# A change to a kernel

A Trainium2 kernel in raw Bass. Each change is traced through the code before it is run; then its result is given, and at the end why.

## The inputs

The reference program's inputs, by name, type and shape:

~~~text
x: float32 [8, 512, 512]
ctx_1024: float32 [8, 120, 512]
L0_xattn_Wk: float32 [512, 512]
L0_xattn_Wv: float32 [512, 512]
L0_xattn_bv: float32 [512]
L0_xattn_Wq: float32 [512, 512]
L0_xattn_bq: float32 [512]
L0_xattn_Wo: float32 [512, 512]
L0_xattn_bo: float32 [512]
L0_ffn_Wg: float32 [512, 8]
L0_ffn_bg: float32 [8]
L0_ffn_W1: float32 [8, 512, 512]
L0_ffn_b1: float32 [8, 512]
L0_ffn_W2: float32 [8, 512, 512]
L0_ffn_b2: float32 [8, 512]
~~~

## The kernel

This version passes the check below. Parts that the changes do not touch are left out, as marked.

~~~python
import concourse.bass as bass
from concourse import mybir
from contextlib import ExitStack
F32 = mybir.dt.float32
F16 = mybir.dt.float16
I32 = mybir.dt.int32
ALU = mybir.AluOpType
ACT = mybir.ActivationFunctionType
AX = mybir.AxisListType
P = 128
D = 512
C = D // P
B = 8
S = 512
K = 120
E = 8
T = B * S
EM = E + 1
EPS = 1e-5
SCALE = float(D) ** -0.5
NT = T // P
U = 8
G = 4
NTURN = NT // U
ROW = D + 4
# ... lines 26 to 28 left out
R = 8
# ... lines 30 to 37 left out
BIAS_LO = 32
# ... lines 39 to 48 left out
NW = 2 * C
WSCALE = 64.0
NEARLY = E - 2
GAP = 2
M = 2
NM = 4
# ... lines 55 to 63 left out
    def __init__(self, sem, base=0):
        self.sem, self.base, self.n = sem, base, 0
# ... lines 66 to 100 left out
def build(nc, x, ctx_in, Wk, Wv, bv, Wq, bq, Wo, bo, Wg, bg, W1, b1, W2, b2, out):
# ... lines 102 to 106 left out
    with ctx:
        def sb(name, shape, dt=F32):
            return ctx.enter_context(nc.sbuf_tensor(name, shape, dt))
        def sem(name):
            return ctx.enter_context(nc.semaphore(name))
        wall = sb("expert_weights", [P, (E * NW + GAP) * D])
        w_split = wall[:, :].bitcast(F16)
        w_of = wall[:, GAP * D:].rearrange("p (e m n) -> p e m n", e=E, m=2)
        kv = sb("keys_values_then_rows_b2", [P, 2 * B * D + R * ROW - R * D])
        kvb = kv[:, 0:2 * B * D].rearrange("p (b m n) -> p b m n", b=B, m=2)
        work = sb("work", [P, U * ROW + 4 * D])
        bias_area = sb("key_bias_split_then_geluT", [P, B * P])
        bias_rows = bias_area[0:BIAS_LO + 1, 0:B * P // 2].bitcast(F16)
        val_gate = sb("value_gate_columns", [K, B * EM])
        split_area = sb("key_bias_then_xn2", [P, B * P])
        key_bias = split_area[0:1 + EM, :]
        b_stage = bias_area[0:BIAS_ROWS, 0:D]
        b_split = sb("b2_split", [BIAS_ROWS, D], F16)
        b1_cols = sb("b1_columns", [P, E, C])
        expert_hot = sb("expert_rows_one_hot", [BIAS_ROWS, E], F16)
        ident = sb("identity", [P, P])
        ones_f = sb("ones_f32", [P, P])
        ones_h = sb("ones_f16", [P, P], F16)
        before = sb("strictly_before", [P, P], F16)
        wg_sb = sb("gate_weights", [P, C, E])
        bg_bc = sb("gate_bias", [P, E])
        wg_mid = sb("gate_weights_centred", [P, C, EM])
        vg_bias = sb("value_gate_bias", [P, EM])
        base_row = sb("expert_base_rows", [P, E])
        first_pick = sb("first_pick_rank", [P, E])
# ... lines 137 to 142 stand in the diff
        stats = sb("stats", [P, U, 6])
        mv1 = sb("mean_var_x", [P, NT, 2])
        sum_sq = sb("square_sums_x1", [P, U])
        squares = sb("squares_unused", [P, D], mybir.dt.bfloat16)
        ve1 = sb("var_eps_x", [P, NT])
        ve2 = sb("var_eps_x1", [P, U])
# ... lines 149 to 156 left out
        za = sb("gate_and_mean_from_x", [P, NT * EM])
        z = sb("gate_and_mean", [P, U, EM])
# ... lines 159 to 162 left out
        pick = sb("expert_one_hot", [P, G, E], F16)
        picks = sb("group_picks", [P, E], F16)
        seen = sb("picks_seen", [P, 2, E], F16)
# ... lines 166 to 176 left out
        early_v = sb("early_table_scratch", [P, NE * E + 2 * NE])
        rows = work[:, 0:U * ROW].rearrange("p (u r) -> p u r", u=U)
        rest = U * ROW
        xn = work[:, rest:rest + D]
        xnT = [work[:, rest + D * n:rest + D * (n + 1)].rearrange("p (c t) -> p c t", c=C) for n in (1, 2)]
        prob = [work[:, rest + 3 * D + P * n:rest + 3 * D + P * n + K] for n in range(2)]
# ... lines 183 to 190 stand in the diff
        xm = w_of[:, NEARLY - 2, :, :].rearrange("p m n -> p (m n)").rearrange("p (u n) -> p u n", u=M * NM)
        xs = w_of[:, E - 1, :, :].rearrange("p m n -> p (m n)").rearrange("p (u n) -> p u n", u=U)
        wk_sb, wq_sb = (w_of[:, 7, m, :].rearrange("p (c n) -> p c n", c=C) for m in range(2))
        wv_sb, wo_sb = (w_of[:, 5, m, :].rearrange("p (c n) -> p c n", c=C) for m in range(2))
        ov = w_of[:, 7, 1, :].bitcast(F16).rearrange("p (h c n) -> p h c n", h=2, c=C)
        ctxT = w_of[:, 6, :, :].rearrange("p m n -> p (m n)")[:, 0:C * B * K].bitcast(F16)\
            .rearrange("p (h c s) -> p h c s", h=2, c=C)
        rrow = [kv[:, ROW * r:ROW * (r + 1)] for r in range(R)]
# ... lines 199 to 201 left out
        xn2_in = [work[:, rest:rest + D], split_area[:, D:2 * D]]
        xn2_turned = split_area[:, 0:D]
        hid = [work[:, rest + D:rest + 2 * D], work[:, D:2 * D]]
        hid_early = kv[:, b2_at + 4 * D:b2_at + 5 * D]
        hid_turned = [work[:, rest + 3 * D:rest + 4 * D], work[:, 2 * D:3 * D]]
        hid_turned_early = kv[:, b2_at + 5 * D:b2_at + 6 * D]
        hid_in = [work[:, rest + 2 * D:rest + 3 * D], work[:, 0:D]]
        hid_in_early = kv[:, b2_at + 3 * D:b2_at + 4 * D]
        x2T = [w_split[:, E * NW * 2 * D + 2 * D * n:E * NW * 2 * D + 2 * D * (n + 1)].rearrange("p (k t) -> p k t", t=P)
               for n in range(2)]
        gelT = [bias_area[:, D * n:D * (n + 1)].bitcast(F16).rearrange("p (k t) -> p k t", t=P) for n in range(2)]
        xn_of = [xn, split_area[:, D:2 * D]]
        xn2_early = [kv[:, b2_at + D * n:b2_at + D * (n + 1)] for n in range(2)]
        ge_at = b2_at + 2 * D
        ge = kv[:, ge_at:ge_at + NJL * E].rearrange("p (j e) -> p j e", j=NJL)
        tv = kv[:, ge_at + NJL * E:ge_at + NJL * (E + 4)].rearrange("p (v j) -> p v j", v=4)
# ... lines 218 to 225 left out
        def hid_in_of(t):
            return hid_in_early if t.half and isinstance(t.j, int) and t.j < NE - 3 else hid_in[t.half]
        bank = [ctx.enter_context(nc.psum_tensor(f"bank{n}", [P, D], F32)) for n in range(8)]
        ranks = bank[1][:, 0:G * E]
        early_ends = bank[1][:, P:P + E]
        ends = bank[1][:, 0:E]
# ... lines 232 to 237 stand in the diff
        high_done = sem("weights_hi_done")
        low_done = sem("weights_lo_done")
        pool_split = sem("weights_split_by_pool")
        b1_in = sem("b1_loaded")
        b_in = sem("b2_loaded")
        b_high = sem("b2_hi_done")
# ... lines 244 to 249 left out
        dve_seq = sem("vector_sequence")
        pool_waits = sem("pool_waits_passed")
        sp_waits = sem("sync_waits_passed")
        pre_mm = sem("preparation_products")
        pre_act = sem("preparation_copies_act")
        rows_split = sem("row_weights_split_parts")
        bias_parts = sem("key_bias_split_parts")
        pre_dve = sem("preparation_copies_dve")
        xg_in = [sem(f"x_group_loaded_{g}") for g in range(NM)]
# ... lines 259 to 308 left out
            else:
                eng.wait_ge(low_done, shared(n) + 1)
        jobs = []
        def job(eng, count=1):
            jobs.extend([eng] * count)
            return len(jobs) - count
# ... lines 315 to 333 stand in the diff
        def copied(eng, n):
            if jobs[n] != "both":
                eng.wait_ge(pre_act if jobs[n] == "act" else pre_dve, copies(jobs[n], n))
            else:
                eng.wait_ge(pre_dve, copies("dve", n))
        def each_step(eng, step, first, end, head=None):
# ... lines 340 to 350 left out
        def _(sp):
            def chunked(w):
                return w.rearrange("(c p) n -> p c n", p=P)
            def load_expert(e, loaded):
                for m, w in enumerate((W1, W2)):
                    sp.dma_start(wall[:, bass.ds((e * NW + m * C + GAP) * D, C * D)].rearrange("p (c n) -> p c n", c=C),
                                 w[bass.ds(e, 1)].rearrange("e (p c) n -> p (e c) n", c=C)).then_inc(loaded, 16)
            for c in range(C):
                sp.dma_start(wk_sb[:, c, :], chunked(Wk)[:, c, :]).then_inc(wkq_in[c], 16)
                sp.dma_start(wq_sb[:, c, :], chunked(Wq)[:, c, :]).then_inc(wkq_in[c], 16)
            def load_group(n):
                g = n % NM
# ... lines 363 to 380 stand in the diff
            def load_x(t, u):
                need(sp, x1_done, 2 * t - 2 * U + 2)
                sp.dma_start(xs[:, u, :], x_rows[bass.ds(t * P, P), :]).then_inc(x_in[u], 16)
            for u in range(U):
                if u == C:
                    load_expert(NEARLY - 1, w_early[NEARLY - 1])
                    sp.wait_ge(pre_mm, NJOBS)
                    sp.wait_ge(pre_dve, copies("dve"))
                    sp.wait_ge(bias_parts, 2)
# ... lines 390 to 392 left out
            load_expert(E - 2, w_late)
# ... lines 394 to 472 left out
        def _(pool):
            seq = Count(pool_seq)
            def link(ins):
                seq.inc(ins)
                pool.wait_ge(pool_seq, seq.value)
# ... lines 478 to 480 left out
            nc.gpsimd.memset(key_bias, 0.0).then_inc(consts, 1)
            nc.gpsimd.memset(bias_rows, 0.0).then_inc(consts, 1)
# ... lines 483 to 505 left out
            nc.gpsimd.memset(wg_mid[:, :, E], -1.0 / D).then_inc(consts, 1)
# ... lines 507 to 511 left out
            def split(n):
                pool.wait_ge(w_early[n // NW], 32)
                if n >= GAP:
                    split_by(pool, n - GAP)
                src = wall[:, (n + GAP) * D:(n + GAP + 1) * D]
                hi, lo = (w_split[:, n * 2 * D + D * h:n * 2 * D + D * (h + 1)] for h in range(2))
# ... lines 518 to 523 stand in the diff
            link(nc.gpsimd.tensor_scalar(ve1[:, :], mv1[:, :, 1], EPS, 1.0, ALU.add, ALU.mult))
            link(nc.gpsimd.tensor_tensor(rstd1[:, :], ve1[:, :], half[:, :], ALU.pow))
            link(nc.gpsimd.tensor_scalar(negm1[:, :], mv1[:, :, 0], -1.0, 0.0, ALU.mult, ALU.add))
            nc.gpsimd.tensor_scalar(za[:, :].rearrange("p (t e) -> p t e", t=NT)[:, :, E], negm1[:, :], 1.0, 0.0, ALU.mult,
                                    ALU.add).then_inc(scal1, 1)
            nc.gpsimd.tensor_tensor(nmr1[:, :], negm1[:, :], rstd1[:, :], ALU.mult).then_inc(scal1, 1)
            nc.gpsimd.tensor_tensor(std1[:, :], ve1[:, :], rstd1[:, :], ALU.mult).then_inc(scal1, 1)
            for e in range(E + 1):
                pool.dma_start(routed[SPAN * e:SPAN * e + P, :], pad_row).then_inc(pad_out, 16)
            pool.wait_ge(pre_mm, NJOBS)
            pool.wait_ge(pre_dve, copies("dve"))
            link(nc.gpsimd.iota(ids, pattern=[[P, U]], base=0, channel_multiplier=1))
            def scale(c, n, g):
                gs = slice(G * g, G * (g + 1))
                wait_apart(pool, stats2, G * n + G, pool_waits)
                c.inc(nc.gpsimd.tensor_scalar(ve2[:, gs], sum_sq[:, gs], 1.0 / D, EPS, ALU.mult, ALU.add))
# ... lines 540 to 542 left out
                c.inc(nc.gpsimd.tensor_scalar(rows[:, gs, D], z[:, gs, E], -1.0, 0.0, ALU.mult, ALU.add))
                c.inc(nc.gpsimd.tensor_scalar(negm2[:, gs], z[:, gs, E], 1.0, 0.0, ALU.mult, ALU.add))
                c.inc(nc.gpsimd.tensor_tensor(zs[:, :, :], z[:, gs, 0:E],
                                              rows[:, gs, D + 1].unsqueeze(2).to_broadcast([P, G, E]), ALU.mult))
                wait_apart(pool, pool_seq, c.value, pool_waits)
                nc.gpsimd.tensor_tensor(zl[:, :, :], zs[:, :, :], bg_bc[:, :].unsqueeze(1).to_broadcast([P, G, E]),
                                        ALU.add).then_inc(scal2, 1)
# ... lines 550 to 565 left out
            pool.wait_ge(ld["bg"], 16)
# ... lines 567 to 572 left out
            def residual(t):
# ... lines 574 to 583 left out
                nc.gpsimd.tensor_tensor(row[:, 0:D], row[:, 0:D], kv[:, bass.ds(ex + b2_at, D)],
                                        ALU.add).then_inc(res_ready, 1)
# ... lines 586 to 611 left out
        def _(act):
            chunk_rows = "(c p) -> c p"
            act.dma_start(brow12[0:C, :], bq.rearrange(chunk_rows, p=P)).then_inc(ld["bias"], 16)
            act.dma_start(brow12[C:2 * C, :], bv.rearrange(chunk_rows, p=P)).then_inc(ld["bias"], 16)
            act.dma_start(brow12[2 * C:3 * C, :], bo.rearrange(chunk_rows, p=P)).then_inc(ld["bias"], 16)
            act.dma_start(wg_sb[:, :, :], Wg.rearrange("(c p) e -> p c e", p=P)).then_inc(ld["wg"], 16)
            act.dma_start(b1_cols[:, :, :], b1.rearrange("e (p c) -> p e c", c=C)).then_inc(b1_in, 16)
            def copy(n, dst, src, scale=1.0):
                assert jobs[n] in ("act", "both")
                act.wait_ge(pre_mm, n + 1)
                nc.scalar.activation(dst, src, ACT.Copy, scale=scale).then_inc(pre_act, 1)
            def high(n):
                if n >= GAP:
# ... lines 625 to 664 stand in the diff
                copy(n, key_bias.rearrange("o (b k) -> o b k", b=B)[:, 4 * h:4 * h + 4, 0:K],
                     bank[n % 8][0:1 + EM, 0:4 * K].rearrange("p (b k) -> p b k", b=4), 1.0 / WSCALE)
            act.wait_ge(pre_act, copies("act", J_KB + 1))
            nc.scalar.activation(bias_rows[0:1, :], key_bias[0:1, :], ACT.Copy).then_inc(bias_parts, 1)
            def high_of(e):
                act.wait_ge(w_early[e], 32)
                for n in range(e * NW, (e + 1) * NW):
                    high(n)
            high_of(NEARLY - 3)
            high_of(NEARLY - 2)
            def normalise(t, j, turn):
                last = isinstance(t, int) and t >= NT - U
                act.wait_ge(x_last_in[j] if last else x_in[j], 16 if last else turn * 16 + 16)
                need(act, tx_done, t - 1)
                src = xs2[j] if last else xs[:, j, :]
                nc.scalar.activation(xn_of[t % 2], src, ACT.Identity, bias=nmr1[:, bass.ds(t, 1)],
                                     scale=rstd1[:, bass.ds(t, 1)]).then_inc(xn_ready, 1)
            def xT(t, j):
                act.wait_ge(tx_done, t + 1)
                need(act, s_done, t - 1)
                nc.scalar.activation(xnT[j % 2], bank[0][:, :].rearrange("p (c t) -> p c t", c=C),
                                     ACT.Copy).then_inc(xT_done, 1)
# ... lines 687 to 709 left out
            act.wait_ge(pre_mm, J_VG + 1)
            act.wait_ge(bias_parts, 2)
            step(-1, U - 1, -1)
            high_of(NEARLY - 1)
            act.wait_ge(pre_mm, NJOBS)
            for k in range(0, NT):
                step(k, k % U, k // U)
                for n in HIGH_AT.get(k, ()):
                    if n == NEARLY * NW:
                        act.wait_ge(w_late, 32)
                    if n >= (E - 1) * NW:
                        act.wait_ge(w_last[n % NW], 16)
                    high(n)
            def x2_high(t):
                act.wait_ge(x2t_done, t.j + 1)
                if isinstance(t.j, int) and t.j < 2:
                    act.wait_ge(low_done, shared(E * NW - 1 + t.j))
                need(act, h_done, t.j - 1)
                nc.scalar.activation(x2T[t.half][:, 0:C, :], xn2_turned.rearrange("p (c t) -> p c t", c=C),
                                     ACT.Copy).then_inc(x2h_done, 1)
            def copy_hidden(t):
# ... lines 731 to 734 left out
                nc.scalar.activation(hid_of(t), bank[UP_BANK[t.half]][:, :], ACT.Copy, scale=1.0 / WSCALE).then_inc(hc_done, 1)
# ... lines 736 to 743 left out
            def g_high(t):
                act.wait_ge(g_done, C * t.j + C)
                need(act, y_done, t.j - 1)
                nc.scalar.activation(gelT[t.half][:, 0:C, :], hid_turned_of(t).rearrange("p (c t) -> p c t", c=C),
                                     ACT.Copy).then_inc(gh_done, 1)
            def copy_bias(n):
                act.wait_ge(bc_mm, n + 1)
                nc.scalar.activation(kv[:, b2_at + D * n:b2_at + D * (n + 1)], bank[SPREAD_BANK[n % 3]][:, :], ACT.Copy,
                                     scale=1.0 / WSCALE).then_inc(bc_done, 1)
# ... lines 753 to 788 left out
        def _(dve):
            seq = Count(dve_seq)
            def link(ins):
                seq.inc(ins)
                dve.wait_ge(dve_seq, seq.value)
            def ready(n):
                assert jobs[n] == "dve"
                dve.wait_ge(pre_mm, n + 1)
            def low_part(n, a, src, scale=1.0):
                assert jobs[n] == "both"
                dve.wait_ge(pre_act, copies("act", n))
                nc.vector.scalar_tensor_tensor(a[1], src, scale, a[0], ALU.mult, ALU.subtract).then_inc(pre_dve, 1)
            def moments_of_x(n):
                dve.wait_ge(xg_in[n % NM], 16 * (n // NM + 1))
                for u in range(M):
                    seq.inc(nc.vector.bn_stats(stats[:, u, :], xm[:, M * (n % NM) + u, :]))
                dve.wait_ge(dve_seq, seq.value)
# ... lines 806 to 814 stand in the diff
            dve.wait_ge(pre_dve, copies("dve", J_BIAS))
            n = J_GSUM
            ready(n)
# ... lines 818 to 827 stand in the diff
                                               WSCALE, w_split[:, bass.ds(n * 2 * D, D)], ALU.mult,
# ... lines 829 to 874 stand in the diff
            dve.wait_ge(scal1, 3)
            def pick_experts(c, n, g):
                def link(ins):
                    c.inc(ins)
                    dve.wait_ge(dve_seq, c.value)
                def over_e(a):
                    return a.unsqueeze(2).to_broadcast([P, G, E])
                def over_t(a):
                    return a.unsqueeze(1).to_broadcast([P, G, E])
# ... lines 884 to 886 left out
                link(nc.vector.tensor_tensor(zt[:, :, :], zt[:, :, :], over_t(first_pick[:, :]), ALU.mult))
# ... lines 888 to 890 left out
            def place(c, n, g):
                gs = slice(G * g, G * (g + 1))
                def link(ins):
                    c.inc(ins)
                    dve.wait_ge(dve_seq, c.value)
# ... lines 896 to 898 left out
                with nc.allow_low_precision(reason="row numbers and counts below 64 are exact"):
                    nc.vector.tensor_reduce(slot_i[:, gs], zt[:, :, :], AX.X, ALU.add).then_inc(slotted, 1)
# ... lines 901 to 903 left out
            def read_scores(t, j):
                dve.wait_ge(s_done, t + 1)
                nc.vector.tensor_scalar(za[:, bass.ds(t * EM, E)], bank[2 + j % 2][:, K:P], std1[:, bass.ds(t, 1)], None,
                                        ALU.mult).then_inc(s_read, 1)
                nc.vector.tensor_reduce(negmax[:, j:j + 1], bank[2 + j % 2][:, 0:K], AX.X, ALU.max,
                                        negate=True).then_inc(s_read, 1)
            def pT(t, j):
                dve.wait_ge(pt_done, t + 1)
                need(dve, pv_done, t - 1)
                nc.vector.tensor_copy(probT[j % 2], bank[4 + j % 2][0:K, 0:P]).then_inc(pT_done, 1)
            def mixed(c, t, j, turn):
                dve.wait_ge(exp_done, t + 1)
                c.inc(nc.vector.reciprocal(rinv[:, j:j + 1], rowsum[:, j:j + 1]))
                dve.wait_ge(dve_seq, c.value)
                dve.wait_ge(pv_done, t + 1)
                nc.vector.scalar_tensor_tensor(z[:, j, :], bank[4 + j % 2][:, P:P + EM], rinv[:, j:j + 1],
                                               za[:, bass.ds(t * EM, EM)], ALU.mult, ALU.add).then_inc(x1_done, 1)
                need(dve, sent[j], 16 * turn)
                x_of = xs2[j] if isinstance(t, int) and t >= NT - U else xs[:, j, :]
                nc.vector.scalar_tensor_tensor(rows[:, j, 0:D], bank[6 + j % 2][:, :], rinv[:, j:j + 1],
                                               x_of, ALU.mult, ALU.add).then_inc(x1_done, 1)
# ... lines 925 to 943 left out
            def x2_low(t):
                dve.wait_ge(x2h_done, t.j + 1)
                nc.vector.tensor_tensor(x2T[t.half][:, C:2 * C, :], xn2_turned.rearrange("p (c t) -> p c t", c=C),
                                        x2T[t.half][:, 0:C, :], ALU.subtract).then_inc(x2l_done, 1)
# ... lines 948 to 963 left out
            def early_table():
# ... lines 965 to 973 left out
                nc.vector.scalar_tensor_tensor(table[:, 0, 0:NE], jota[:, 0:NE], float(P), tv_e[:, 1, :], ALU.mult,
                                               ALU.add).then_inc(early_tabled, 1)
                nc.vector.tensor_scalar(table[:, 1, 0:NE], tv_e[:, 0, :], float(E - 1), float(NW * 2 * D), ALU.min,
                                        ALU.mult).then_inc(early_tabled, 1)
                nc.vector.tensor_scalar(early_ex[:, :], tv_e[:, 0, :], float(E - 1), 1.0, ALU.min,
                                        ALU.mult).then_inc(early_tabled, 1)
                nc.vector.tensor_scalar(table[:, 3, 0:NE], tv_e[:, 0, :], float(E - 1), float(C), ALU.min,
                                        ALU.mult).then_inc(early_tabled, 1)
# ... lines 982 to 1009 left out
            def g_low(t):
                dve.wait_ge(gh_done, t.j + 1)
                nc.vector.tensor_tensor(gelT[t.half][:, C:2 * C, :], hid_turned_of(t).rearrange("p (c t) -> p c t", c=C),
                                        gelT[t.half][:, 0:C, :], ALU.subtract).then_inc(gl_done, 1)
            def finish(t):
                dve.wait_ge(y_done, t.j + 1)
                dve.wait_ge(res_ready, t.j + 1)
                nc.vector.scalar_tensor_tensor(rrow[t.buf][:, 0:D], bank[DOWN_BANK[t.half]][:, :], 1.0 / WSCALE,
                                               rrow[t.buf][:, 0:D], ALU.mult, ALU.add).then_inc(out_done, 1)
# ... lines 1019 to 1062 left out
            nc.vector.scalar_tensor_tensor(table[:, 0, NE:NJ], tv[:, 1, :], float(DUMMY), tv[:, 2, :], ALU.add,
                                           ALU.add).then_inc(tabled, 1)
            for n, width in ((1, NW * 2 * D), (2, D), (3, C)):
                nc.vector.tensor_scalar(table[:, n, NE:NJ], tv[:, 0, :], float(E - 1), float(width), ALU.min,
                                        ALU.mult).then_inc(tabled, 1)
# ... lines 1068 to 1078 left out
            each_step(dve, step, 5, NJ + 4)
        @block.tensor
        def _(pe):
            mm = nc.tensor.matmul
            PARTS = ((0, 0), (0, 1), (1, 0))
            def free(n):
# ... lines 1085 to 1096 stand in the diff
            nc.tensor.transpose(bank[n % 8][:, 0:3 * C], brow12[:, :], ident[0:3 * C, 0:3 * C]).then_inc(pre_mm, 1)
            pe.wait_ge(ld["wg"], 16)
            n = J_GSUM
# ... lines 1100 to 1113 stand in the diff
                if b % 4 == 0:
                    pe.wait_ge(ctx_half[b // 4], 16)
                for c in range(C):
# ... lines 1117 to 1129 stand in the diff
            free(J_WOG)
            bq_cols = [bcol[:, e:e + 1] for e in range(C)]
            wg_cols = [wg_mid[:, e, :] for e in range(C)]
            for k in range(C):
# ... lines 1134 to 1179 stand in the diff
                n = J_KB + h
                free(n)
                for k in range(C):
                    for u, v in PARTS:
                        last = mm(bank[n % 8][0:1 + EM, 0:4 * K], row_split[:, u, k, :],
# ... lines 1185 to 1208 stand in the diff
            def transpose_x(t, j):
                pe.wait_ge(xn_ready, t + 1)
                need(pe, xT_done, t)
                for c in range(C):
                    last = nc.tensor.transpose(bank[0][:, P * c:P * (c + 1)], xn_of[t % 2][:, P * c:P * (c + 1)],
                                               ident[:, :])
                last.then_inc(tx_done, 1)
            def scores(t, j, b):
                pe.wait_ge(xT_done, t + 1)
                for c in range(C):
                    mm(bank[2 + j % 2][:, 0:P], xnT[j % 2][:, c, :], kv[:, bass.ds(b * (2 * D) + c * P, P)],
                       start=(c == 0), stop=False)
                mm(bank[2 + j % 2][:, 0:P], ones_h[0:BIAS_LO + 1, :], bias_rows[:, bass.ds(b * P, P)],
                   start=False, stop=True).then_inc(s_done, 1)
            def transpose_p(t, j):
                pe.wait_ge(exp_done, t + 1)
                need(pe, x1_done, 2 * t - 3)
                nc.tensor.transpose(bank[4 + j % 2][0:K, 0:P], prob[j % 2], ident[:, :]).then_inc(pt_done, 1)
            def mix(t, j, b):
                pe.wait_ge(pT_done, t + 1)
                need(pe, x1_done, 2 * t - 2)
                mm(bank[4 + j % 2][:, P:P + EM], probT[j % 2], val_gate[:, bass.ds(b * EM, EM)], start=True, stop=True)
# ... lines 1231 to 1264 left out
            def product(o, a, first, begun=False):
# ... lines 1266 to 1269 left out
                for c in range(C):
                    last = mm(o, a[:, C + c, :], w_split[:, bass.ds(first + 2 * c * D, D)], start=False, stop=(c == C - 1))
# ... lines 1272 to 1312 left out
            pe.wait_ge(low_done, shared(E * NW))
# ... lines 1314 to 1327 left out
            mm(ends, ones_h[:, :], seen[:, 0, :], start=True, stop=True).then_inc(counted, 1)
# ... lines 1329 to 1375 left out
~~~

## The check

Each version is built for the chip and then run in the instruction-level simulator with its race detector on. The run must end, and the outputs must be finite and agree with the reference within bounds. A version can fail by a data race, a semaphore race, a deadlock, NaN or inf, wrong values, a read of memory that it has not written, or a refusal by the build. The simulator fills memory that was never written with NaN and refuses most reads of bytes that still belong to an earlier tile.

## Change 1, to the kernel above

~~~diff
--- before.py
+++ after.py
@@ -137,6 +137,7 @@
         half = sb("minus_half", [P, NT])
         brow12 = sb("bias_rows", [3 * C, P])
         bcol = sb("bias_columns", [P, 3 * C])
+        bv_split = sb("value_bias_split", [P, 2, C], F16)
         wo_gate = sb("wo_gate", [P, C, EM])
         row_weights = sb("row_weights", [P, C, 1 + EM])
         row_split = sb("row_weights_split", [P, 2, C, 1 + EM], F16)
@@ -183,8 +184,9 @@
         probT = [work[0:K, rest + 3 * D + 2 * P + P * n:rest + 3 * D + 2 * P + P * (n + 1)] for n in range(2)]
         ctx_nat = work[:, 0:B * D].rearrange("p (b n) -> p b n", b=B)
         kq = work[:, rest:rest + C * D].bitcast(F16).rearrange("p (h c n) -> p h c n", h=2, c=C)
-        woT = kvb[:, 0:C, 1, :]
-        bv_bc, bo_cb = (work[:, C * D + D * n:C * D + D * (n + 1)].rearrange("p (c t) -> p c t", c=C) for n in range(2))
+        wk_split, wq_split = (w_of[:, 1, m, :].bitcast(F16).rearrange("p (h c n) -> p h c n", h=2, c=C) for m in range(2))
+        wv_split = work[:, 0:C * D].bitcast(F16).rearrange("p (h c n) -> p h c n", h=2, c=C)
+        woT = kv[:, 0:2 * C * D].bitcast(F16).rearrange("p (c m h n) -> p m h c n", c=C, m=2, h=2)[:, 1]
         val_bias = work[:, C * D + 2 * D:C * D + 3 * D]
         bo_bc = kvb[:, B - 2, 1, :]
         pad_row = kv[:, (2 * B - 1) * D:(2 * B - 1) * D + ROW]
@@ -232,6 +234,10 @@
         ld = {n: sem(f"loaded_{n}") for n in ("wv", "wo", "wg", "bias", "bo", "bg")}
         ctx_half = [sem(f"ctx_half_{h}_loaded") for h in range(2)]
         wkq_in = [sem(f"wk_wq_chunk_{c}_loaded") for c in range(C)]
+        wkq_high = sem("wk_wq_hi_done")
+        wkq_low = sem("wk_wq_lo_done")
+        wv_parts = sem("wv_chunks_split")
+        bv_parts = sem("value_bias_split_parts")
         w_early = [sem(f"expert_{e}_loaded") for e in range(NEARLY)]
         w_late = sem("expert_6_loaded")
         w_last = [sem(f"last_expert_chunk_{n}_loaded") for n in range(NW)]
@@ -315,19 +321,19 @@
         J_KQ = job("both", C)
         J_BIAS = job("dve")
         J_GSUM = job("dve")
-        J_WOT = job("act", C)
         J_CTX = job("both", B)
+        J_WOT = job("both", C)
+        J_KEYS = job("act", 2 * C)
         J_OV = job("both", C)
         J_U = job("act")
         J_WOG = job("act")
-        J_KEYS = [job("act") for _ in range(C)]
+        J_VB = job("dve")
         J_WVG = job("act")
-        J_KEYS += [job("act") for _ in range(C)]
-        J_VB = job("dve")
         J_VGB = job("dve")
         J_KB = job("act", 2)
+        J_VAL = [job("dve")]
         J_VG = job("dve")
-        J_VAL = job("dve", B)
+        J_VAL += [job("dve") for _ in range(B - 1)]
         NJOBS = len(jobs)
         def copies(who, n=NJOBS - 1):
             return sum(1 for w in jobs[:n + 1] if w in (who, "both"))
@@ -363,18 +369,19 @@
                 need(sp, stats1, M * (n - NM + 1))
                 sp.dma_start(xm[:, M * g:M * (g + 1), :],
                              x_rows[P * M * n:P * M * (n + 1), :].rearrange("(t p) d -> p t d", p=P)).then_inc(xg_in[g], 16)
-            sp.dma_start(wo_sb, chunked(Wo)).then_inc(ld["wo"], 16)
             for h in range(2):
                 sp.dma_start(ctx_nat[0:K, 4 * h:4 * h + 4, :],
                              ctx_in[4 * h:4 * h + 4].rearrange("b k d -> k b d")).then_inc(ctx_half[h], 16)
+            sp.dma_start(wo_sb, chunked(Wo)).then_inc(ld["wo"], 16)
             sp.dma_start(wv_sb, chunked(Wv)).then_inc(ld["wv"], 16)
             for n in range(NM):
                 load_group(n)
+            load_expert(0, w_early[0])
             for n in range(NM, NT // M):
-                if n % NM == 0 and n // NM <= NEARLY - 2:
-                    load_expert(n // NM - 1, w_early[n // NM - 1])
                 load_group(n)
-            load_expert(3, w_early[3])
+            sp.wait_ge(pre_mm, J_KQ + C)
+            for e in range(1, NEARLY - 2):
+                load_expert(e, w_early[e])
             sp.wait_ge(stats1, NT)
             load_expert(NEARLY - 2, w_early[NEARLY - 2])
             sp.wait_ge(pre_mm, J_WVG + 1)
@@ -518,6 +525,13 @@
                 link(nc.gpsimd.tensor_scalar(src, src, WSCALE, 1.0, ALU.mult, ALU.mult))
                 link(nc.gpsimd.tensor_scalar(hi, src, 1.0, 0.0, ALU.mult, ALU.add))
                 nc.gpsimd.tensor_tensor(lo, src, hi, ALU.subtract).then_inc(pool_split, 1)
+            pool.wait_ge(ld["wv"], 16)
+            pool.wait_ge(pre_mm, J_CTX + B)
+            for e in range(C):
+                link(nc.gpsimd.tensor_scalar(wv_sb[:, e, :], wv_sb[:, e, :], WSCALE, 1.0, ALU.mult, ALU.mult))
+                link(nc.gpsimd.tensor_scalar(wv_split[:, 0, e, :], wv_sb[:, e, :], 1.0, 0.0, ALU.mult, ALU.add))
+                nc.gpsimd.tensor_tensor(wv_split[:, 1, e, :], wv_sb[:, e, :], wv_split[:, 0, e, :], ALU.subtract)\
+                    .then_inc(wv_parts, 1)
             for n in POOL_UNITS:
                 split(n)
             pool.wait_ge(stats1, NT)
@@ -625,40 +639,46 @@
                     split_by(act, n - GAP)
                 nc.scalar.activation(w_split[:, bass.ds(n * 2 * D, D)], wall[:, bass.ds((n + GAP) * D, D)],
                                      ACT.Copy, scale=WSCALE).then_inc(high_done, 1)
+            for c in range(C):
+                act.wait_ge(wkq_in[c], 32)
+                for part, w in ((wk_split, wk_sb), (wq_split, wq_sb)):
+                    nc.scalar.activation(part[:, 0, c, :], w[:, c, :], ACT.Copy, scale=WSCALE).then_inc(wkq_high, 1)
             for k in range(C):
                 n = J_KQ + k
-                copy(n, kq[:, 0, k, :], bank[n % 8][:, :], WSCALE)
-            for k in range(C):
-                n = J_WOT + k
-                copy(n, woT[:, k, :], bank[n % 8][:, :])
+                copy(n, kq[:, 0, k, :], bank[n % 8][:, :], 1.0 / WSCALE)
             for b in range(B):
                 n = J_CTX + b
                 copy(n, ctxT[:, 0, :, K * b:K * (b + 1)], bank[n % 8][:, 0:C * K].rearrange("p (c s) -> p c s", c=C))
+            for k in range(C):
+                n = J_WOT + k
+                copy(n, woT[:, 0, k, :], bank[n % 8][:, :], WSCALE)
             act.dma_start(bo_bc, bo.partition_broadcast(P)).then_inc(ld["bo"], 16)
             act.dma_start(bg_bc[:, :], bg.partition_broadcast(P)).then_inc(ld["bg"], 16)
+            for m in range(2 * C):
+                n = J_KEYS + m
+                h, c = m // C, m % C
+                dst = kvb[:, 4 * h:4 * h + 4, 0, P * c:P * c + K]
+                copy(n, dst, bank[n % 8][:, 0:4 * K].rearrange("p (b k) -> p b k", b=4), SCALE / WSCALE)
             for k in range(C):
                 n = J_OV + k
-                copy(n, ov[:, 0, k, :], bank[n % 8][:, :], WSCALE)
-                if k == C - 1:
-                    n = J_U
-                    copy(n, row_weights[:, :, 0], bank[n % 8][:, 0:C], SCALE)
-                    n = J_WOG
-                    copy(n, wo_gate[:, :, :], bank[n % 8][:, 0:C * EM].rearrange("p (c e) -> p c e", c=C))
-            for m in range(2 * C):
-                if m == C:
-                    n = J_WVG
-                    copy(n, row_weights[:, :, 1:1 + EM], bank[n % 8][:, 0:C * EM].rearrange("p (c e) -> p c e", c=C))
-                    act.wait_ge(pre_act, copies("act", J_WVG))
-                    nc.scalar.activation(row_split[:, 0, :, :], row_weights[:, :, :], ACT.Copy, scale=WSCALE)\
-                        .then_inc(rows_split, 1)
-                n = J_KEYS[m]
-                c, h = m // 2, m % 2
-                dst = kvb[:, 4 * h:4 * h + 4, 0, P * c:P * c + K]
-                copy(n, dst, bank[n % 8][:, 0:4 * K].rearrange("p (b k) -> p b k", b=4), SCALE / WSCALE)
-                if m % C == 0:
-                    act.wait_ge(w_early[1 + m // C], 32)
-                for q in range(2):
-                    high(NW + 2 * m + q)
+                copy(n, ov[:, 0, k, :], bank[n % 8][:, :], 1.0 / WSCALE)
+                if k == 1:
+                    act.wait_ge(w_early[1], 32)
+                    for m in range(C):
+                        high(NW + m)
+            n = J_U
+            copy(n, row_weights[:, :, 0], bank[n % 8][:, 0:C], SCALE)
+            n = J_WOG
+            copy(n, wo_gate[:, :, :], bank[n % 8][:, 0:C * EM].rearrange("p (c e) -> p c e", c=C))
+            for m in range(C, NW):
+                high(NW + m)
+            n = J_WVG
+            copy(n, row_weights[:, :, 1:1 + EM], bank[n % 8][:, 0:C * EM].rearrange("p (c e) -> p c e", c=C), 1.0 / WSCALE)
+            act.wait_ge(pre_act, copies("act", J_WVG))
+            nc.scalar.activation(row_split[:, 0, :, :], row_weights[:, :, :], ACT.Copy, scale=WSCALE).then_inc(rows_split, 1)
+            act.wait_ge(w_early[2], 32)
+            for m in range(NW):
+                high(2 * NW + m)
             act.wait_ge(consts, NCONST)
             for h in range(2):
                 n = J_KB + h
@@ -806,9 +826,14 @@
                 for u in range(M):
                     nc.vector.bn_aggr(mv1[:, M * n + u, :], stats[:, u, :]).then_inc(stats1, 1)
                 dve.wait_ge(stats1, M * (n + 1))
+            for c in range(C):
+                for m, (part, w) in enumerate(((wk_split, wk_sb), (wq_split, wq_sb))):
+                    dve.wait_ge(wkq_high, 2 * c + m + 1)
+                    nc.vector.scalar_tensor_tensor(part[:, 1, c, :], w[:, c, :], WSCALE, part[:, 0, c, :], ALU.mult,
+                                                   ALU.subtract).then_inc(wkq_low, 1)
             for k in range(C):
                 n = J_KQ + k
-                low_part(n, [kq[:, h, k, :] for h in range(2)], bank[n % 8][:, :], WSCALE)
+                low_part(n, [kq[:, h, k, :] for h in range(2)], bank[n % 8][:, :], 1.0 / WSCALE)
             n = J_BIAS
             ready(n)
             nc.vector.tensor_copy(bcol[:, :], bank[n % 8][:, 0:3 * C]).then_inc(pre_dve, 1)
@@ -818,10 +843,17 @@
             dve.wait_ge(ld["wg"], 16)
             nc.vector.scalar_tensor_tensor(wg_mid[:, :, 0:E], bank[n % 8][:, 0:E].unsqueeze(1).to_broadcast([P, C, E]),
                                            -1.0 / D, wg_sb[:, :, :], ALU.mult, ALU.add).then_inc(pre_dve, 1)
+            nc.vector.tensor_scalar(bv_split[:, 0, :], bcol[:, C:2 * C], WSCALE, None, ALU.mult).then_inc(bv_parts, 1)
+            dve.wait_ge(bv_parts, 1)
+            nc.vector.scalar_tensor_tensor(bv_split[:, 1, :], bcol[:, C:2 * C], WSCALE, bv_split[:, 0, :], ALU.mult,
+                                           ALU.subtract).then_inc(bv_parts, 1)
             for b in range(B):
                 n = J_CTX + b
                 low_part(n, [ctxT[:, h, :, K * b:K * (b + 1)] for h in range(2)],
                      bank[n % 8][:, 0:C * K].rearrange("p (c s) -> p c s", c=C))
+            for k in range(C):
+                n = J_WOT + k
+                low_part(n, [woT[:, h, k, :] for h in range(2)], bank[n % 8][:, :], WSCALE)
             def low(n):
                 dve.wait_ge(high_done, shared(n) + 1)
                 nc.vector.scalar_tensor_tensor(w_split[:, bass.ds(n * 2 * D + D, D)], wall[:, bass.ds((n + GAP) * D, D)],
@@ -829,46 +861,50 @@
                                                ALU.subtract).then_inc(low_done, 1)
             for n in range(0, NT // M):
                 moments_of_x(n)
-                if n == 3:
-                    dve.wait_ge(pre_mm, J_CTX + B)
-                    link(nc.vector.tensor_copy(bv_bc, bcol[:, C:2 * C].unsqueeze(2).to_broadcast([P, C, P])))
-                    link(nc.vector.tensor_copy(bo_cb, bcol[:, 2 * C:3 * C].unsqueeze(2).to_broadcast([P, C, P])))
-                if 3 <= n < 3 + C:
-                    k = n - 3
-                    low_part(J_OV + k, [ov[:, h, k, :] for h in range(2)], bank[(J_OV + k) % 8][:, :], WSCALE)
-            for n in range(NW, 3 * NW):
-                low(n)
-                if n == NW + 9:
-                    dve.wait_ge(rows_split, 1)
-                    nc.vector.scalar_tensor_tensor(row_split[:, 1, :, :], row_weights[:, :, :], WSCALE,
-                                                   row_split[:, 0, :, :], ALU.mult, ALU.subtract)\
-                        .then_inc(rows_split, 1)
+            def ov_low(k):
+                low_part(J_OV + k, [ov[:, h, k, :] for h in range(2)], bank[(J_OV + k) % 8][:, :], 1.0 / WSCALE)
+            ov_low(0)
+            ov_low(1)
+            for m in range(C):
+                low(NW + m)
+            ov_low(2)
+            ov_low(3)
+            for m in range(C, NW):
+                low(NW + m)
+            n = J_VB
+            ready(n)
+            dve.wait_ge(ld["bo"], 16)
+            nc.vector.scalar_tensor_tensor(val_bias, bank[n % 8][:, :], 1.0 / (WSCALE * WSCALE), bo_bc, ALU.mult, ALU.add)\
+                .then_inc(pre_dve, 1)
+            dve.wait_ge(rows_split, 1)
+            nc.vector.scalar_tensor_tensor(row_split[:, 1, :, :], row_weights[:, :, :], WSCALE, row_split[:, 0, :, :],
+                                           ALU.mult, ALU.subtract).then_inc(rows_split, 1)
             for c in range(C):
                 link(nc.vector.tensor_copy(kvb[:, :, 0, P * c + K:P * (c + 1)],
                                            wg_mid[:, c:c + 1, 0:E].to_broadcast([P, B, E])))
-            n = J_VB
-            ready(n)
-            dve.wait_ge(ld["bo"], 16)
-            nc.vector.tensor_tensor(val_bias, bank[n % 8][:, :], bo_bc, ALU.add).then_inc(pre_dve, 1)
             n = J_VGB
             ready(n)
             nc.vector.tensor_copy(vg_bias[:, :], bank[n % 8][:, 0:EM]).then_inc(pre_dve, 1)
             dve.wait_ge(pre_dve, copies("dve", J_VGB))
-            n = J_VG
-            ready(n)
-            nc.vector.tensor_tensor(val_gate[:, :].rearrange("p (b e) -> p b e", b=B),
-                                    bank[n % 8][0:K, 0:B * (1 + EM)].rearrange("p (b e) -> p b e", b=B)[:, :, 1:1 + EM],
-                                    vg_bias[0:K, :].unsqueeze(1).to_broadcast([K, B, EM]), ALU.add).then_inc(pre_dve, 1)
-            dve.wait_ge(bias_parts, 1)
-            nc.vector.tensor_tensor(bias_rows[BIAS_LO:BIAS_LO + 1, :], key_bias[0:1, :], bias_rows[0:1, :], ALU.subtract)\
-                .then_inc(bias_parts, 1)
+            for m in range(NW):
+                low(2 * NW + m)
             for b in range(B):
-                n = J_VAL + b
+                n = J_VAL[b]
                 ready(n)
                 if b == B - 1:
                     dve.wait_ge(pad_out, 16 * (E + 1))
                 nc.vector.scalar_tensor_tensor(kvb[0:K, b, 1, :], bank[n % 8][0:K, :], 1.0 / WSCALE,
                                                val_bias[0:K, :], ALU.mult, ALU.add).then_inc(pre_dve, 1)
+                if b == 0:
+                    n = J_VG
+                    ready(n)
+                    nc.vector.tensor_tensor(val_gate[:, :].rearrange("p (b e) -> p b e", b=B),
+                                            bank[n % 8][0:K, 0:B * (1 + EM)].rearrange("p (b e) -> p b e", b=B)[:, :, 1:1 + EM],
+                                            vg_bias[0:K, :].unsqueeze(1).to_broadcast([K, B, EM]), ALU.add)\
+                        .then_inc(pre_dve, 1)
+                    dve.wait_ge(bias_parts, 1)
+                    nc.vector.tensor_tensor(bias_rows[BIAS_LO:BIAS_LO + 1, :], key_bias[0:1, :], bias_rows[0:1, :],
+                                            ALU.subtract).then_inc(bias_parts, 1)
                 for m in range(3):
                     low((NEARLY - 3) * NW + 3 * b + m)
             dve.wait_ge(ld["bg"], 16)
@@ -1085,12 +1121,15 @@
                 if n >= 8:
                     copied(pe, n - 8)
             for e in range(C):
-                pe.wait_ge(wkq_in[e], 32)
-                for k in range(C):
-                    last = mm(bank[(J_KQ + k) % 8][:, :], wk_sb[:, e, P * k:P * (k + 1)], wq_sb[:, e, :],
-                              start=(e == 0), stop=(e == C - 1))
-                    if e == C - 1:
-                        last.then_inc(pre_mm, 1)
+                pe.wait_ge(wkq_high, 2 * e + 2)
+                for u, v in ((0, 0), (1, 0), (0, 1)):
+                    if u + v:
+                        pe.wait_ge(wkq_low, 2 * e + 1 + v)
+                    for k in range(C):
+                        last = mm(bank[(J_KQ + k) % 8][:, :], wk_split[:, u, e, P * k:P * (k + 1)], wq_split[:, v, e, :],
+                                  start=(e == 0 and u + v == 0), stop=(e == C - 1 and v == 1))
+                        if e == C - 1 and v == 1:
+                            last.then_inc(pre_mm, 1)
             pe.wait_ge(consts, NCONST)
             pe.wait_ge(ld["bias"], 48)
             n = J_BIAS
@@ -1100,14 +1139,6 @@
             for e in range(C):
                 last = mm(bank[n % 8][:, 0:E], ones_f[:, :], wg_sb[:, e, :], start=(e == 0), stop=(e == C - 1))
             last.then_inc(pre_mm, 1)
-            pe.wait_ge(ld["wo"], 16)
-            for k in range(C):
-                n = J_WOT + k
-                free(n)
-                for c in range(C):
-                    last = nc.tensor.transpose(bank[n % 8][:, P * c:P * (c + 1)], wo_sb[:, c, P * k:P * (k + 1)],
-                                               ident[:, :])
-                last.then_inc(pre_mm, 1)
             for b in range(B):
                 n = J_CTX + b
                 free(n)
@@ -1117,13 +1148,35 @@
                     last = nc.tensor.transpose(bank[n % 8][:, K * c:K * (c + 1)], ctx_nat[0:K, b, P * c:P * (c + 1)],
                                                ident[0:K, 0:K])
                 last.then_inc(pre_mm, 1)
+            pe.wait_ge(ld["wo"], 16)
+            for k in range(C):
+                n = J_WOT + k
+                free(n)
+                for c in range(C):
+                    last = nc.tensor.transpose(bank[n % 8][:, P * c:P * (c + 1)], wo_sb[:, c, P * k:P * (k + 1)],
+                                               ident[:, :])
+                last.then_inc(pre_mm, 1)
             def small(n, i, w, cols, width):
                 k, e = i // C, i % C
                 return mm(bank[n % 8][:, width * k:width * (k + 1)], w[:, e, P * k:P * (k + 1)], cols[e],
                           start=(e == 0), stop=(e == C - 1))
-            pe.wait_ge(ld["wv"], 16)
+            for k in range(C):
+                copied(pe, J_KQ + k)
+            for h in range(2):
+                for b in range(4 * h, 4 * h + 4):
+                    copied(pe, J_CTX + b)
+                for c in range(C):
+                    n = J_KEYS + C * h + c
+                    free(n)
+                    for k in range(C):
+                        for u, v in PARTS:
+                            last = mm(bank[n % 8][:, 0:4 * K], kq[:, u, k, P * c:P * (c + 1)],
+                                      ctxT[:, v, k, 4 * K * h:4 * K * (h + 1)],
+                                      start=(k == 0 and u + v == 0), stop=(k == C - 1 and u == 1))
+                    last.then_inc(pre_mm, 1)
             for k in range(C):
                 copied(pe, J_WOT + k)
+            pe.wait_ge(wv_parts, C)
             copied(pe, J_BIAS)
             copied(pe, J_GSUM)
             free(J_U)
@@ -1134,46 +1187,37 @@
                 n = J_OV + k
                 free(n)
                 for e in range(C):
-                    last = mm(bank[n % 8][:, :], wv_sb[:, e, P * k:P * (k + 1)], woT[:, e, :],
-                              start=(e == 0), stop=(e == C - 1))
+                    for u, v in PARTS:
+                        last = mm(bank[n % 8][:, :], wv_split[:, u, e, P * k:P * (k + 1)], woT[:, v, e, :],
+                                  start=(e == 0 and u + v == 0), stop=(e == C - 1 and u == 1))
                     last_u = small(J_U, C * k + e, wk_sb, bq_cols, 1)
                     last_wog = small(J_WOG, C * k + e, wo_sb, wg_cols, EM)
                 last.then_inc(pre_mm, 1)
             last_u.then_inc(pre_mm, 1)
             last_wog.then_inc(pre_mm, 1)
-            for k in range(C):
-                copied(pe, J_KQ + k)
-            for b in range(B):
-                copied(pe, J_CTX + b)
-            copied(pe, J_WOG)
-            free(J_WVG)
-            wo_cols = [wo_gate[:, e, :] for e in range(C)]
-            for c in range(C):
-                for h in range(2):
-                    n = J_KEYS[2 * c + h]
-                    free(n)
-                    for k in range(C):
-                        for u, v in PARTS:
-                            last = mm(bank[n % 8][:, 0:4 * K], kq[:, u, k, P * c:P * (c + 1)],
-                                      ctxT[:, v, k, 4 * K * h:4 * K * (h + 1)],
-                                      start=(k == 0 and u + v == 0), stop=(k == C - 1 and u == 1))
-                        if c < C // 2:
-                            last_wvg = small(J_WVG, C * (2 * c + h) + k, wv_sb, wo_cols, EM)
-                    last.then_inc(pre_mm, 1)
-                    if 2 * c + h == C - 1:
-                        last_wvg.then_inc(pre_mm, 1)
             n = J_VB
             free(n)
-            pe.wait_ge(dve_seq, 4 * M + 2)
+            pe.wait_ge(bv_parts, 2)
             for e in range(C):
-                last = mm(bank[n % 8][:, :], bv_bc[:, e, :], woT[:, e, :], start=(e == 0), stop=(e == C - 1))
+                for u, v in PARTS:
+                    last = mm(bank[n % 8][:, :], bv_split[:, u, e:e + 1].to_broadcast([P, P]), woT[:, v, e, :],
+                              start=(e == 0 and u + v == 0), stop=(e == C - 1 and u == 1))
+            last.then_inc(pre_mm, 1)
+            n = J_WVG
+            free(n)
+            copied(pe, J_WOG)
+            wo_cols = [wo_gate[:, e, :] for e in range(C)]
+            for i in range(C * C):
+                last = small(n, i, wv_sb, wo_cols, EM)
             last.then_inc(pre_mm, 1)
             n = J_VGB
             free(n)
             for e in range(C):
-                mm(bank[n % 8][:, 0:EM], bv_bc[:, e, :], wo_gate[:, e, :], start=(e == 0), stop=False)
+                mm(bank[n % 8][:, 0:EM], bcol[:, C + e:C + e + 1].to_broadcast([P, P]), wo_gate[:, e, :],
+                   start=(e == 0), stop=False)
             for e in range(C):
-                last = mm(bank[n % 8][:, 0:EM], bo_cb[:, e, :], wg_mid[:, e, :], start=False, stop=(e == C - 1))
+                last = mm(bank[n % 8][:, 0:EM], bcol[:, 2 * C + e:2 * C + e + 1].to_broadcast([P, P]), wg_mid[:, e, :],
+                          start=False, stop=(e == C - 1))
             last.then_inc(pre_mm, 1)
             pe.wait_ge(rows_split, 2)
             for h in range(2):
@@ -1185,24 +1229,25 @@
                                   ctxT[:, v, k, 4 * K * h:4 * K * (h + 1)],
                                   start=(k == 0 and u + v == 0), stop=(k == C - 1 and u == 1))
                 last.then_inc(pre_mm, 1)
-            n = J_VG
-            free(n)
-            for h in range(2):
-                copied(pe, J_KB + h)
-            for b in range(B):
-                last = nc.tensor.transpose(bank[n % 8][0:K, (1 + EM) * b:(1 + EM) * (b + 1)], key_bias[:, P * b:P * b + K],
-                                           ident[0:1 + EM, 0:1 + EM])
-            last.then_inc(pre_mm, 1)
             for k in range(C):
                 copied(pe, J_OV + k)
             for b in range(B):
-                n = J_VAL + b
+                n = J_VAL[b]
                 free(n)
                 for k in range(C):
                     for u, v in PARTS:
                         last = mm(bank[n % 8][0:K, :], ctxT[:, u, k, K * b:K * (b + 1)], ov[:, v, k, :],
                                   start=(k == 0 and u + v == 0), stop=(k == C - 1 and u == 1))
                 last.then_inc(pre_mm, 1)
+                if b == 0:
+                    n = J_VG
+                    free(n)
+                    for h in range(2):
+                        copied(pe, J_KB + h)
+                    for q in range(B):
+                        last = nc.tensor.transpose(bank[n % 8][0:K, (1 + EM) * q:(1 + EM) * (q + 1)],
+                                                   key_bias[:, P * q:P * q + K], ident[0:1 + EM, 0:1 + EM])
+                    last.then_inc(pre_mm, 1)
             pe.wait_ge(pre_act, copies("act"))
             pe.wait_ge(pre_dve, copies("dve"))
             pe.wait_ge(bias_parts, 2)
~~~

### Trace

1. Hunks in order.
   - `bv_split` is added, F16 [P,2,4].
   - `wk_split`, `wq_split` (`w_of[:,1]`), `wv_split` (`work`) and an F16 `woT` (`kv`) are new views. `bv_bc` and `bo_cb` go.
   - Semaphores `wkq_high`, `wkq_low`, `wv_parts` and `bv_parts` are added.
   - The job list is reordered, and `J_VAL` becomes a list.
   - SP loads ctx before Wo. Expert 0 comes early, and experts 1 to 3 come after `pre_mm >= J_KQ + C`.
   - Pool splits Wv.
   - ACT gets high parts, new scales and a new order.
   - DVE gets low parts, bias split and a new order. Its two bias broadcasts go.
   - PE gets three-part products, broadcast stationary operands and a new order.

2. Job numbers are KQ 0-3, BIAS 4, GSUM 5, CTX 6-13, WOT 14-17, KEYS 18-25, OV 26-29, U 30, WOG 31, VB 32, WVG 33, VGB 34, KB 35-36, VAL0 37, VG 38 and VAL1-7 39-45, so `NJOBS` is 46. PE increments `pre_mm` in that order. ACT copies 0-3, 6-13, 14-17, 18-25, 26-29, 30, 31, 33, 35, 36. DVE copies 0-3, 4, 5, 6-13, 14-17, 26-29, 32, 34, 37, 38, 39-45. Both match the tags, so each `copies(...)` count names its own job.

3. Are the Wk/Wq parts ready when read? ACT raises `wkq_high` twice per chunk, wk first. DVE waits for `2*c+m+1` and raises `wkq_low`. For e=0, PE waits for high 2, then low 1 for (1,0), then low 2 for (0,1). For e=3 the values are 8, 7 and 8. Each bank 0-3 starts once, at e=0 with (0,0), and stops at e=3 with v=1. The four groups sit in four banks, so no start clears another's bits.

4. Who else uses `w_of[:,1]`, floats 5120-9215 of `wall`? Expert 1's raw load goes there and now follows `sp.wait_ge(pre_mm, J_KQ + C)`, value 4, after the last KQ product. That product itself waited for low 8. Expert 0's split units 0-7 write floats 0-5119. Unit 10 is the first to write at 5120, and it waits for `w_early[1]`. No overlap is left.

5. `wv_split` takes `work` floats 0-2047, inside `ctx_nat` (0-4095). Pool waits for `pre_mm >= J_CTX + B` = 14, after every context transpose. Links order scale, high and low across the Q7 cores. The third operation needs no link, since the next chunk touches other bytes. PE waits for `wv_parts` 4 before any read of `wv_sb` or `wv_split`. `val_bias` is 3072-3583, clear of `wv_split`. `kq` starts at 4128.

6. `woT` in halves is (c, m, h, n) = (4,2,2,512). Taking m=1 gives floats 512-1023 of each 1024, which is `kvb[:, c, 1, :]`. KEYS writes m=0 only. `bo_bc` is b=6 and `pad_row` starts at b=7, m=1, both outside b=0-3. VAL0 overwrites b=0 only once `pre_mm` reaches 38, past the VB product at 33.

7. Scales: KQ is 64·64/64 = 64, as `kq` was. WOT is 64 and OV is 64·64/64 = 64, which VAL divides by 64. VB is divided by 4096. WVG reads the in-place 64-fold `wv_sb` and divides by 64. WOG and U read raw weights. VGB reads raw `bcol` and unscaled `wo_gate`. The dropped low-by-low term is of order 2^-22. Values agree.

8. Do PSUM banks collide? U is bank 6 (job 22 copied), WOG 7 (23), OV 2-5 (18-21), VB 0 (24), WVG 1 (25), VGB 2 (26), KB 3-4 (27, 28), VAL0 5 (29), VG 6 (30). The last VAL, 45, is bank 5 after job 37. `free(n)` guards each; for WVG it precedes the small products. For a "both" job DVE reads only after ACT's copy is complete, so the two never read a bank together. In the small banks each column group ends before the next `start`, so cleared bits do no harm.

9. Does the ACT/DVE interleave stall? ACT copies OV0 and OV1, then runs high(8) to high(11). high(10) needs unit 8 split, and DVE does low(8) after `ov_low(1)`, whose ACT copies are already issued. OV2 and OV3 then let DVE pass `ov_low(2)` and `ov_low(3)`. high(12) needs low(10), which is earlier on DVE. WVG needs PE past VB, whose product needs only `woT` parts and `bv_parts`. high(18) needs low(16), which DVE runs after VGB; VGB needs `wo_gate`, already copied. `rows_split` goes ACT 1, DVE 2, then PE runs KB. No cycle appears.

10. DVE at b=0 copies VAL0, then waits for VG, which needs both KB copies. ACT makes them before `high_of(NEARLY - 3)`, so low(24) is not needed first. ACT's wait for `bias_parts` 2 is met by DVE before its first low of that loop. The last low, 47, needs expert 5, loaded after `pre_mm` 34.

11. Do the SP waits hold? Group loads n>=4 need `stats1`. DVE reaches its moments after WOT, which of SP's loads needs only Wk, Wq, ctx and Wo, all issued earlier. Waiting for `J_WVG + 1` = 34 still covers the last reads of `wk_sb`, `wo_sb` and `wv_sb`, because OV, U, WOG and WVG are jobs 26-31 and 33. `ov` overwrites `wq_sb` after OV0's product, long after its converters.

12. The removed `pe.wait_ge(dve_seq, 4*M + 2)` guarded `bv_bc` and `bo_cb`. Their replacement reads `bcol`, covered by `copied(pe, J_BIAS)`, and `bv_split`, covered by `bv_parts` 2. DVE's first split operation follows its wait for BIAS, and the second waits for `bv_parts` 1. `dve_seq` falls by two, but printed users take `seq.value`. Users in omitted lines cannot be checked.

13. Is a stationary operand with column step 0 legal? It is [P,1] broadcast to [P,P], partitions from dim 0. The Trainium skill's TensorE page puts the fast-weight-load column step between -1,023 and 1,024, which includes 0 for the F16 form. Whether the builder objects to the F32 form is not shown. `bv_split` adds 16 bytes of data per partition; the total cannot be formed, as allocations are left out.

14. Forecast: no fault is found. The riskiest new access is `wk_split`/`wq_split` lying in expert 1's load area, closed by `sp.wait_ge(pre_mm, J_KQ + C)`. What remains is the step-0 operand and omitted users of renumbered names. The version is expected to pass.

Verdict before the run: it passes the check (chance of passing: 83 in 100).

### Result

The version passed the check. It also gave the right result on a Trainium2 chip.

## Why change 1 passed

A near version failed with a data race:

~~~text
PsumBankConflict: PSUM bank conflict (core 0): PE WRITE(bank6) and the earlier Activation READ(bank6) both use PSUM bank 6, partitions 0-31, and nothing orders them: the earlier instruction is Activation instruction #18 and engine PE is only synchronized with Activation instructions through #17.
Prior Instruction I-2080 : ACT Activation wait:S[preparation_products]>=7 out=[dt.float16@expert_weights_set+51200:[[67584, 128], [960, 4], [1, 120]]] in=[dt.float32@bank6_set:[[512, 128], [1, 480]], 0, 1, 0] func=ActivationFunctionType.Copy  update:S[preparation_copies_act]++1
[cut]
~~~

From that version to this one:

~~~diff
--- before.py
+++ after.py
@@ -1149,13 +1149,4 @@
                                                ident[0:K, 0:K])
                 last.then_inc(pre_mm, 1)
-            for b in range(B):
-                n = J_CTX + b
-                free(n)
-                if b % 4 == 0:
-                    pe.wait_ge(ctx_half[b // 4], 16)
-                for c in range(C):
-                    last = nc.tensor.transpose(bank[n % 8][:, K * c:K * (c + 1)], ctx_nat[0:K, b, P * c:P * (c + 1)],
-                                               ident[0:K, 0:K])
-                last.then_inc(pre_mm, 1)
             pe.wait_ge(ld["wo"], 16)
             for k in range(C):
~~~

The easiest place to break is the moved order of context transposes and Wo transposes over eight banks. `J_CTX = job("both", B)` gives jobs 6 to 13, so job 6 is in bank 6. The next printed writer of bank 6 is job 14, the first of `J_WOT`. Its `free(n)` runs `if n >= 8:` and `copied(pe, n - 8)`, a wait on `pre_dve` for job 6. DVE's `low_part` itself first waits for ACT's copy, so that one wait orders PE behind both readers.

The near version ran the `J_CTX` loop twice. In the second run b=0 gives n=6 again, and `free(6)` waits for nothing because 6 is below 8. The transpose therefore writes bank 6 while ACT may still read job 6. The message names that pair: ACT's copy after `preparation_products` reaches 7, against a PE write of bank 6. PE's last guard there that reaches an ACT copy was job 11's, which waits for job 3 (jobs 12 and 13 wait for jobs 4 and 5, which only DVE copies); this is likely the message's "through #17". The guard works only if each job number is produced once and in order, which is the code's own rule. That engines may not share a bank and quadrant comes from the PSUM skill page and the message. Both transpose loops now stand once.

The trace in hindsight. Steps 2 and 8 decided it: PE's job order and `free(n)`. Step 8 lists banks only from OV (job 26) onward, so the reuse of bank 6 by job 14 was covered only by the general rule.

Step 9 is false where it says VB's product "needs only `woT` parts and `bv_parts`": `free(n)` for job 32 also waits for ACT's copy of job 24. That copy comes earlier on ACT, so no cycle follows.

Step 9's `split_by` reasoning, step 12's `dve_seq` users and the space total in step 13 rested on left-out lines. Step 13's step-0 operand was an open doubt; the build, the check and the chip run with the right result settle it for this kernel.

To carry over. When job blocks that share rotating PSUM banks are moved, check that each block is issued exactly once in job-number order, since a guard on job n - 8 does not protect a bank against a second issue of the same job.
